# A change to a kernel

A Trainium2 kernel in raw Bass. Each change is traced through the code before it is run; then its result is given, and at the end why.

## The inputs

From the reference program:

~~~python
kernel_name = 'mk_prb_d4_jaxref_r8_775e81'
~~~

The reference program's inputs, by name, type and shape:

~~~text
L0_attn_inputs: float32 [16, 256, 128]
L0_attn_W_in: float32 [128, 512]
L0_attn_K_conv: float32 [4, 1, 256]
L0_attn_b_conv: float32 [256]
L0_attn_W_x: float32 [128, 96]
L0_attn_W_dt: float32 [64, 256]
L0_attn_b_dt: float32 [256]
L0_attn_A_log: float32 [256, 16]
L0_attn_D: float32 [256]
L0_attn_W_out: float32 [256, 128]
L0_attn_b_out: float32 [128]
L0_ffn_norm_weight: float32 [128]
L0_ffn_router_weight: float32 [16, 128]
L0_ffn_router_bias: float32 [16]
L0_ffn_fc1_weight: float32 [12, 512, 128]
L0_ffn_fc1_bias: float32 [12, 512]
L0_ffn_fc2_weight: float32 [12, 128, 512]
L0_ffn_fc2_bias: float32 [12, 128]
L0_ffn_constant_vectors: float32 [2, 128]
L1_attn_Wq: float32 [128, 128]
L1_attn_bq: float32 [128]
L1_attn_Wk: float32 [128, 128]
L1_attn_bk: float32 [128]
L1_attn_Wv: float32 [128, 128]
L1_attn_bv: float32 [128]
L1_attn_Wo: float32 [128, 128]
L1_attn_bo: float32 [128]
L1_ffn_w1: float32 [8, 352, 128]
L1_ffn_w2: float32 [8, 128, 352]
L1_ffn_w3: float32 [8, 352, 128]
L1_ffn_new_w1: float32 [1, 352, 128]
L1_ffn_new_w2: float32 [1, 128, 352]
L1_ffn_new_w3: float32 [1, 352, 128]
L1_ffn_gate_weight: float32 [8, 128]
L1_ffn_new_gate_weight: float32 [1, 128]
L1_ffn_gate_bias: float32 [1]
L2_attn_w_qkv: float32 [128, 384]
L2_attn_b_qkv: float32 [384]
L2_attn_a_q: float32 [8, 16]
L2_attn_b_q: float32 [16, 8]
L2_attn_a_v: float32 [8, 16]
L2_attn_b_v: float32 [16, 8]
L2_attn_w_proj: float32 [128, 128]
L2_attn_b_proj: float32 [128]
L2_ffn_ln_g: float32 [128]
L2_ffn_ln_b: float32 [128]
L2_ffn_attn_w: float32 [128, 128]
L2_ffn_attn_b: float32 [128]
L2_ffn_gate_w: float32 [128, 8]
L2_ffn_w1: float32 [8, 128, 512]
L2_ffn_b1: float32 [8, 512]
L2_ffn_w2: float32 [8, 512, 128]
L2_ffn_b2: float32 [8, 128]
L2_ffn_next_w: float32 [128, 128]
L2_ffn_next_b: float32 [128]
L3_attn_ln_g: float32 [128]
L3_attn_ln_b: float32 [128]
L3_attn_W_in: float32 [128, 640]
L3_attn_b_in: float32 [640]
L3_attn_W_out: float32 [256, 128]
L3_attn_b_out: float32 [128]
L3_attn_gamma_q: float32 [128]
L3_attn_beta_q: float32 [128]
L3_attn_gamma_k: float32 [128]
L3_attn_beta_k: float32 [128]
L3_ffn_wg: float32 [128, 8]
L3_ffn_w1: float32 [8, 128, 512]
L3_ffn_b1: float32 [8, 512]
L3_ffn_w2: float32 [8, 512, 128]
L3_ffn_b2: float32 [8, 128]
~~~

## The kernel

This version passes the check below. Parts that the changes do not touch are left out, as marked.

~~~python
from collections import namedtuple
from contextlib import ExitStack, contextmanager
import concourse.bass as bass
from concourse import mybir
F32 = mybir.dt.float32
BF16 = mybir.dt.bfloat16
I32 = mybir.dt.int32
ALU = mybir.AluOpType
ACT = mybir.ActivationFunctionType
AX_X = mybir.AxisListType.X
P = 128
D = 128
BATCH, T = 16, 256
N = BATCH * T
NT = N // P
QT = T // P
HEADS = 16
# ... lines 18 to 23 left out
DI, DS, DTR, TAPS = 256, 16, 64, 4
# ... lines 25 to 49 left out
def section(nc, title, *names):
    sems = [nc.alloc_semaphore(f"{title}_{n}") for n in names]
    with ExitStack() as ctx:
        def sb(name, shape, dt=F32):
            return ctx.enter_context(nc.sbuf_tensor(f"{title}_{name}", shape, dt))
# ... lines 55 to 59 left out
def setup(nc, g, t, x_in):
    with section(nc, "setup", "filled", "consts") as s, nc.Block() as block:
        @block.sync
        def _(sp):
# ... lines 64 to 68 left out
        def _(pool):
            for b, v in ((g.ident, 0.0), (g.ident_b, 0.0), (g.neg_b, 0.0), (g.ones_b, 1.0), (g.before, 0.0),
                         (g.ones_row, 1.0), (g.zeros, 0.0)):
                nc.gpsimd.memset(b[:], v).then_inc(s.filled, 1)
            nc.gpsimd.memset(g.blank[:], 0.0).then_inc(s.filled, 1)
            nc.gpsimd.memset(g.xn_row[:, :, D:ROW], 0.0).then_inc(s.filled, 1)
            pool.wait_ge(s.filled, 9)
# ... lines 76 to 87 left out
def normalise(nc, g, title, src, dst, dst_t, scale_col=None, bias_col=None, pool_job=None,
# ... lines 89 to 93 left out
    with section(nc, title, "cols_in", "stats_done", "aggr_done", "var_ready", "std_ready", "rstd_step", "xn_ready",
                 "turned", "t_ready", "job_done", "router_in", "router_scaled", "zeroed", "logits_done", "row_in", "r2_step",
                 "r2_sqrt", "xr_ready", "centre_set", "centred", "w_ready", *ROUTE, *MIX) as s:
        W = s.sb("router", [P, max(n_exp, 1)])
# ... lines 98 to 101 left out
        std = s.sb("std", [P, NT])
        rstd = g.rstd
        inv = s.sb("inv", [P, NT])
# ... lines 105 to 113 left out
        job = beside(s, s.sb) if beside else None
# ... lines 115 to 117 left out
        with nc.Block() as block:
            @block.sync
            def _(sp):
# ... lines 121 to 125 left out
                if router is not None:
                    sp.dma_start(W[:], router).then_inc(s.router_in, 16)
# ... lines 128 to 154 left out
            def _(pool):
# ... lines 156 to 160 left out
            def _(dve):
# ... lines 162 to 183 left out
                if router_scale is not None:
                    dve.wait_ge(s.router_in, 32)
                    nc.vector.tensor_scalar(W[:], W[:], wc[:, 0:1], None, ALU.mult).then_inc(s.router_scaled, 1)
# ... lines 187 to 203 left out
            def _(pe):
# ... lines 205 to 249 left out
            def _(act):
                def roots():
                    act.wait_ge(s.var_ready, 1)
                    nc.scalar.activation(std[:], rstd[:], ACT.Sqrt).then_inc(s.std_ready, 1)
# ... lines 254 to 264 left out
                for b in range(NT // G):
                    if raw and b == 2:
                        act.wait_ge(s.centred, 1)
                        nc.scalar.copy(W[:], g.ps[:, LB - 1, 0:n_exp]).then_inc(s.w_ready, 1)
# ... lines 269 to 291 left out
def second_root(nc, dve, step, root, var, std, inv, r2):
# ... lines 293 to 299 left out
    c.step(v.tensor_tensor(r2[:], var[:], inv[:], ALU.mult))
def second_factor(nc, g, dve, step, root, var, std, inv, r2):
    second_variance(nc, g, dve, step, var)
    second_root(nc, dve, step, root, var, std, inv, r2)
def mamba_front(nc, g, t, u, gate_d, delta, bc_d, r, disp, ybuf, scattered, f):
    SHIFTS = ((1, 0), (0, -1), (2, 1), (3, 2))
    AT_COUNT, AT_SIGMOID = 3, 3
    CH = 512
    NCH = N // CH
    W = 2 * DS
    FROM, BESIDE = 6, 5
    GROUP, LAG = 8, 8
    with section(nc, "front", *ROUTE, "xz_ready", "gate_ready", "gate_out0", "gate_out1", "act_done", "biased",
# ... lines 313 to 319 left out
        w_bc = s.sb("w_bc", [P, W])
        w_dt = s.sb("w_dt", [P, DI])
        b_dt = s.sb("b_dt", [P, DC])
        dtx = s.sb("dtx", [P, 2, CH])
        bc = s.sb("bc", [W, 2, CH])
        with ExitStack() as early:
            job = routing(nc, g, s, lambda name, shape, dt=F32: early.enter_context(
                nc.sbuf_tensor(f"route0_{name}", shape, dt)), t, "route0", E0, 2, CAP0, FIRST_MLP0, r, banks=(4, 5),
                scale=r.r2[:])
# ... lines 329 to 338 left out
        def cols(ch):
            return slice(ch * CH, (ch + 1) * CH)
        with nc.Block() as block:
            @block.sync
            def _(sp):
# ... lines 344 to 360 left out
                for ch in range(BESIDE, NCH):
                    store_rows(ch)
                for p in range(2):
                    sp.wait_ge(gate_out[p], BATCH // 2 * 16)
                    sp.wait_ge(bc_out[p], NCH // 2 * 16)
                sp.wait_ge(s.rows_set, 32)
            @block.gpsimd
            def _(pool):
# ... lines 369 to 387 left out
            def _(pe):
                def chunk(ch):
# ... lines 390 to 398 left out
                    nc.tensor.matmul(g.ps[0:W, bc_bank(ch), :], w_bc[:], x, start=True,
# ... lines 400 to 438 left out
            def _(act):
# ... lines 440 to 473 left out
                for ch in range(3, NCH):
# ... lines 475 to 480 left out
                logarithm(NCH - 1)
            @block.vector
            def _(dve):
                def take(ch):
# ... lines 485 to 489 left out
                    nc.vector.tensor_copy(bc[:, ch % 2], g.ps[0:W, bc_bank(ch), :]).then_inc(s.bc_done, 1)
# ... lines 491 to 531 left out
                for ch in range(2, NCH - 1):
# ... lines 533 to 535 left out
                finish(NCH - 1)
def mamba_scan(nc, g, t, u, gate_d, delta, bc_d, disp, ybuf, r, scattered, f):
# ... lines 538 to 543 left out
    RING, HELD, AHEAD, HELD_X = 3, 4, 3, 4
# ... lines 545 to 551 left out
    NGRP = NT // GRP
# ... lines 553 to 558 left out
    with section(nc, "scan", *names, "skip_made", "zeroed", "du_ready", "bu_made",
# ... lines 560 to 568 left out
        hc = s.sb("hc", [P, RING, DC, TT])
# ... lines 570 to 579 left out
        rows_in, stored = s.sems[:NGRP], (s.stored0, s.stored1)
# ... lines 581 to 600 left out
        with nc.Block() as block:
            @block.sync
            def _(sp):
# ... lines 604 to 626 left out
                def load_tokens(e):
                    if e >= HELD_X:
                        sp.wait_ge(stored[e % 2], ((e - HELD_X) // 2 + 1) * CT * 16)
# ... lines 630 to 644 left out
                for q in range(NQ):
# ... lines 646 to 658 left out
                    if q == Q_LOAD:
                        for p in range(2):
                            sp.wait_ge(stored[p], NE // 2 * CT * 16)
# ... lines 662 to 669 left out
            def _(pool):
# ... lines 671 to 674 left out
                def give_back(e, i):
# ... lines 676 to 678 left out
                    pool.indirect_dma_start(ybuf, bass.IndirectOffsetOnAxis(ap=place, axis=0), eyo[:, e % 2, i, :], None,
                                            bounds_check=ybuf.shape[0] - 1, oob_is_err=False).then_inc(stored[e % 2], 16)
# ... lines 681 to 706 left out
            def _(pe):
# ... lines 708 to 714 left out
                def sum_states(q, c):
                    if c == 0:
                        pe.wait_ge(s.hc_ready, q + 1)
                    nc.tensor.matmul(g.ps[:, Y0 + c, :], g.ident[:], hc[:, q % RING, c], start=False,
# ... lines 719 to 808 left out
            def _(act):
# ... lines 810 to 874 left out
            def _(dve):
# ... lines 876 to 882 left out
                def product(q):
                    dve.wait_ge(s.scan_done, q + 1)
                    dve.wait_ge(c_in[q % HELD], (q // HELD + 1) * 16)
                    if q >= RING:
                        dve.wait_ge(s.sum_done, (q - RING + 1) * DC)
                    v.tensor_tensor(hc[:, q % RING], decays(q), c_rows[:, q % HELD, None, :].to_broadcast([P, DC, TT]),
# ... lines 889 to 895 left out
                def take_result(e):
                    dve.wait_ge(s.y_ready, e + 1)
                    if e >= 2:
                        dve.wait_ge(stored[e % 2], e // 2 * CT * 16)
# ... lines 900 to 913 left out
def scatter(nc, pool, done, src, disp, r, top, tiles=range(NT)):
    for i in tiles:
        for k in range(top):
            pool.indirect_dma_start(disp, bass.IndirectOffsetOnAxis(ap=r.scat_i[:, k, i:i + 1], axis=0),
                                    src[:, i, :], None, bounds_check=disp.shape[0] - 1,
# ... lines 919 to 923 left out
def scatter_choice(nc, pool, done, disp, g, r, n):
    k, i = divmod(n, NT)
    pool.indirect_dma_start(disp, bass.IndirectOffsetOnAxis(ap=r.scat_i[:, k, i:i + 1], axis=0), g.xn_row[:, i, :], None,
                            bounds_check=disp.shape[0] - 1, oob_is_err=False).then_inc(done, 16)
def routing(nc, g, s, sb, t, title, n_exp, top, cap, first, r, banks=(1, 2), scale=None):
    E, K = n_exp, top
    LB, (POS, TOT) = 7, banks
    biased = title in ("route0", "route1")
    bias = r.bias if title == "route0" else sb("bias", [P, E])
# ... lines 933 to 963 left out
    def sync(sp):
        if title == "route1":
            sp.dma_start(bias[:], t["f1_gate_b"].to_broadcast([P, E])).then_inc(s.r_in, 16)
    def tensor(pe):
        pe.wait_ge(s.r_chosen, 1)
        ch = chosen[:].rearrange("p t e -> p (t e)")
        nc.tensor.matmul(g.ps[:, POS, 0:NT * E], g.before[:], ch, start=True, stop=True)
        nc.tensor.matmul(g.ps[:, TOT, 0:NT * E], g.ones_b[:], ch, start=True, stop=True).then_inc(s.r_pos, 1)
    def scalar(act):
        act.wait_ge(s.r_shift, 1)
        if title == "route0":
            nc.scalar.activation(val[:, 0, :], sm[:], ACT.Tanh, scale=0.5)
            nc.scalar.activation(val[:, 1, :], sm[:], ACT.Tanh, scale=-0.5).then_inc(s.r_exp, 1)
        else:
            nc.scalar.activation(p[:], lg[:], ACT.Sigmoid if title == "route1" else ACT.Exp
# ... lines 979 to 983 left out
    def vector_choice(dve):
# ... lines 985 to 987 left out
        if title == "route0":
# ... lines 989 to 1002 left out
        if biased:
            c.step(v.tensor_tensor(p[:] if title == "route0" else lg[:], lps, per_expert(bias[:]), ALU.add))
        if title == "route3":
            c.step(v.tensor_reduce(mx[:], lg[:], AX_X, ALU.max))
            c.step(v.tensor_tensor(lg[:], lg[:], per_token(mx[:]), ALU.subtract))
        if title != "route0":
            dve.sem_inc(s.r_shift, 1)
            dve.wait_ge(s.r_exp, 1)
        if title == "route3":
# ... lines 1012 to 1023 left out
        if title == "route0":
# ... lines 1025 to 1032 left out
    def vector_place(dve):
# ... lines 1034 to 1063 left out
        else:
# ... lines 1065 to 1079 left out
            if title == "route0":
# ... lines 1081 to 1108 left out
    job = Names()
    job.sync, job.tensor, job.scalar, job.vector, job.gpsimd = sync, tensor, scalar, vector, gpsimd
    job.vector_choice, job.vector_place = vector_choice, vector_place
    return job
def route_and_mix(nc, g, s, sb, t, r, k, in_done, m_out, later_loads):
    job = routing(nc, g, s, sb, t, "route1", E1, 2, None, 0, r, scale=g.rstd[:])
# ... lines 1115 to 1127 left out
def grouped(nc, g, s, sb, disp, ybuf, r, w13, w2):
# ... lines 1129 to 1137 left out
    stored = (s.stored0, s.stored1)
# ... lines 1139 to 1144 left out
    def sync(sp):
        for j in range(AHEAD1, NJ):
            sp.wait_ge(stored[j % 2], ((j - AHEAD1) // 2 + 1) * 16)
            load_tokens(sp, j)
# ... lines 1149 to 1213 left out
    def vector(dve):
# ... lines 1215 to 1228 left out
        def give(j):
# ... lines 1230 to 1233 left out
            if j >= 2:
                dve.wait_ge(stored[p], j // 2 * 16)
# ... lines 1236 to 1245 left out
    def gpsimd(pool):
        nc.gpsimd.memset(wc[:, :, :, H1:H1_WIDE], 0.0).then_inc(s.pads_set, 1)
        for j in range(NJ):
            pool.wait_ge(s.y_out, j + 1)
            pool.indirect_dma_start(ybuf, bass.IndirectOffsetOnAxis(ap=xin[:, j % AHEAD1, ID:ID + 1].bitcast(I32), axis=0),
                                    yo[:, j % 2, :], None, bounds_check=2 * N - 1,
                                    oob_is_err=False).then_inc(stored[j % 2], 16)
        for p in range(2):
            pool.wait_ge(stored[p], len(range(p, NJ, 2)) * 16)
    job = Names()
    job.sync, job.tensor, job.scalar, job.vector, job.gpsimd = sync, tensor, scalar, vector, gpsimd
    job.first_tokens = first_tokens
    return job
def layer1(nc, g, t, m_out):
    with ExitStack() as c:
        r = Names()
        r.rows_i = c.enter_context(nc.sbuf_tensor("rows1", [P, 2, NT], I32))
        r.scat_i = c.enter_context(nc.sbuf_tensor("places1", [P, 2, NT], I32))
        r.w = c.enter_context(nc.sbuf_tensor("w1", [P, 2, NT], F32))
        r.tile_e = c.enter_context(nc.sbuf_tensor("tile_e", [1, TILES1], I32))
# ... lines 1266 to 1269 left out
        m = c.enter_context(section(nc, "moe1", "scattered", "weights_in"))
        r.scattered, r.weights_in = m.scattered, m.weights_in
        w13 = c.enter_context(nc.sbuf_tensor("grouped_w13", [P, E1, 2 * H1], F32))
        w2 = c.enter_context(nc.sbuf_tensor("grouped_w2", [P, E1, len(H1_CUTS) * D], F32))
# ... lines 1274 to 1291 left out
def layer3(nc, g, t, out):
    with ExitStack() as c:
        r = Names()
        r.rows_i = c.enter_context(nc.sbuf_tensor("rows3", [P, 1, NT], I32))
        r.scat_i = c.enter_context(nc.sbuf_tensor("places3", [P, 1, NT], I32))
        r.w = c.enter_context(nc.sbuf_tensor("w3", [P, 1, NT], F32))
        disp = nc.dram_tensor("disp3", (E3 * CAP3, ROW), F32, kind="Internal").ap()
        ybuf = nc.dram_tensor("ybuf3", (N, D), F32, kind="Internal").ap()
        r.r2 = c.enter_context(nc.sbuf_tensor("factor3", [P, NT], F32))
        r.row = None
        gated_and_experts(nc, g, t, out, disp, ybuf, r)
def gated_and_experts(nc, g, t, out, disp, ybuf, r):
# ... lines 1304 to 1310 left out
    HELD = 3
    GRP = 4
    NGRP = NT // GRP
# ... lines 1314 to 1316 left out
    with section(nc, "gau", *ROUTE, *names, "w_in", "xs_ready", "turned", "xt_ready",
# ... lines 1318 to 1331 left out
        ex_in, ew_in, stored = (s.ex_in0, s.ex_in1, s.ex_in2), (s.ew_in0, s.ew_in1), (s.stored0, s.stored1)
# ... lines 1333 to 1343 left out
        job = routing(nc, g, s, s.sb, t, "route3", E3, 1, CAP3, 0, r, banks=(H_BANK, TY_BANK), scale=g.rstd[:])
        r2 = r.r2
# ... lines 1346 to 1370 left out
        with nc.Block() as block:
            @block.sync
            def _(sp):
# ... lines 1374 to 1376 left out
                def load_tokens(e):
                    if e >= HELD:
                        for p in range(2):
                            sp.wait_ge(stored[p], landed(p, e - HELD + 1))
# ... lines 1381 to 1390 left out
                for p in range(2):
                    sp.wait_ge(stored[p], landed(p, E3))
# ... lines 1393 to 1404 left out
            def _(pool):
# ... lines 1406 to 1411 left out
                for i in range(NT):
                    pool.indirect_dma_start(disp, bass.IndirectOffsetOnAxis(ap=r.scat_i[:, 0, i:i + 1], axis=0),
                                            g.xn_row[:, i, :], None, bounds_check=disp.shape[0] - 1,
# ... lines 1415 to 1417 left out
                for c in range(NC):
                    lo, n = CUTS[c % 2]
                    pool.wait_ge(s.y_out, c + 1)
                    for i in range(n):
                        place = exin[:, c // 2 % HELD, lo + i, ID:ID + 1].bitcast(I32)
                        pool.indirect_dma_start(ybuf, bass.IndirectOffsetOnAxis(ap=place, axis=0), eyo[:, c % 2, i, :],
                                                None, bounds_check=N - 1, oob_is_err=False).then_inc(stored[c % 2], 16)
            @block.tensor
            def _(pe):
# ... lines 1427 to 1554 left out
            def _(act):
                def scaled_rows(b):
# ... lines 1557 to 1560 left out
                    for i in range(QT):
                        tile = b * QT + i
                        ins = nc.scalar.activation(xs[:, b % 4, i, :], g.xn[:, tile, :], ACT.Copy,
                                                   scale=r2[:, tile:tile + 1])
# ... lines 1565 to 1630 left out
            def _(dve):
# ... lines 1632 to 1683 left out
                def take_result(c):
# ... lines 1685 to 1688 left out
                    if c >= 2:
                        dve.wait_ge(stored[c % 2], landed(c % 2, c // 2))
# ... lines 1691 to 1716 left out
                        add(b)
                    take_result(c - 1)
                    for n in combined_at(step):
                        combine(n)
                for n in range(NGRP):
                    if combine_step(n) >= STEPS:
# ... lines 1723 to 1748 stand in the diff
        for ch in range(NCH - PB, NCH):
            chunk_stored(eng, ch)
    def tensor(pe, beside):
        def product(ch, m):
            if not 0 <= ch < NCH:
                return
            if ch >= BANKS:
                pe.wait_ge((s.p_low_q, s.p_low_k)[m], ch - BANKS + 1)
            nc.tensor.matmul(bank(ch, m), w[:, m, :], g.xn_t[:, ch * CH:(ch + 1) * CH], start=True,
                             stop=True).then_inc((s.p_yq, s.p_yk)[m], 1)
        def subtract_high(ch):
            if not 0 <= ch < NCH:
                return
            for m, high, left in ((0, s.p_high_q, s.p_rem_q), (1, s.p_high_k, s.p_rem_k)):
                pe.wait_ge(high, ch + 1)
                nc.tensor.matmul(bank(ch, m), g.neg_b[:], parts[:, ch % PB, HIGH[m]], start=False,
                                 stop=True, skip_group_check=True).then_inc(left, 1)
        def subtract_mid(ch):
            if not 0 <= ch < NCH:
                return
            for m, mid, left in ((0, s.p_mid_q, s.p_last_q), (1, s.p_mid_k, s.p_last_k)):
                pe.wait_ge(mid, ch + 1)
                nc.tensor.matmul(bank(ch, m), g.neg_b[:], parts[:, ch % PB, MID[m]], start=False,
                                 stop=True, skip_group_check=True).then_inc(left, 1)
        pe.wait_ge(s.p_w_in, 64)
        for ch in range(NCH + 2):
# ... lines 1775 to 1778 left out
            if ch >= NCH - 1:
                beside(ch - NCH + 1)
        pe.wait_ge(s.p_low_q, NCH)
        pe.wait_ge(s.p_low_k, NCH)
    def vector(dve, beside):
        def take(ch, ready, part, done):
            if not 0 <= ch < NCH:
                return
            dve.wait_ge(ready, ch + 1)
            if part is HIGH and ch >= PB:
                dve.wait_ge(stored[ch % PB], ch // PB * 32)
            nc.vector.tensor_scalar(parts[:, ch % PB, part[0]], bank(ch, 0), b[:, 0:1], None, ALU.add).then_inc(done, 1)
        dve.wait_ge(s.p_w_in, 64)
        for ch in range(NCH + 2):
            take(ch, s.p_yq, HIGH, s.p_high_q)
            take(ch - 2, s.p_last_q, LOW, s.p_low_q)
            take(ch - 1, s.p_rem_q, MID, s.p_mid_q)
            if ch >= NCH - 1:
                beside(ch - NCH + 1)
    def scalar(act):
        def take(ch, ready, part, done):
            if not 0 <= ch < NCH:
                return
            act.wait_ge(ready, ch + 1)
            if part is HIGH and ch >= PB:
                act.wait_ge(stored[ch % PB], ch // PB * 32)
            nc.scalar.activation(parts[:, ch % PB, part[1]], bank(ch, 1), ACT.Identity, bias=b[:, 1:2]).then_inc(done, 1)
        act.wait_ge(s.p_w_in, 64)
        for ch in range(NCH + 2):
            take(ch - 2, s.p_last_k, LOW, s.p_low_k)
# ... lines 1809 to 1815 stand in the diff
              ybuf=None, r=None, dense=None):
    PAIRS = HEADS // 2
    NP = BATCH * PAIRS
    NG = HEADS // 4
    LEAD = 12
    RING = 4
    BUFS = 4
    KR, KM = 48, 50
    HR = P // 2
    W = 3 * P if causal else 2 * T
# ... lines 1826 to 1829 left out
    FILLS = BUFS + 3
    MID = (6 if moe else 4) * PAIRS
    GRP = 4
    NGRP = NT // GRP
    FIRST_GRP = MID // PAIRS // 2
    NCH = N // 512
# ... lines 1836 to 1840 left out
    if dense:
        names += ["fc_in", "fw_in0", "fw_in1", "f_r2", "f_sqrt", "f_xs", "f_turned", "f_x2", "f_att", "f_xa", "f_up", "f_act",
                  "f_y", "f_yt", "f_z", "f_zb", "f_zg", "f_added"]
    with section(nc, title, *names, *PROJECT, "w_in", "filled", "ones_set", "consts", "biased", "qk_in0", "qk_in1", "qk_in2", "qk_in3",
# ... lines 1845 to 1851 left out
        qs = s.sb("qs", [P, BUFS, PAIRS, T], BF16)
        ks = s.sb("ks", [P, BUFS, PAIRS, T], BF16)
        vx = s.sb("vx", [P, 2, QT, HEADS, P // 4])
        mb = s.sb("mb", [P, 2, PAIRS, 2 * (3 if causal else 2)])
# ... lines 1856 to 1860 left out
        mx_in = (s.mx_in0, s.mx_in1)
        gathered = s.sems[:NGRP]
        p_w = s.sb("p_w", [P, 2, D])
        p_b = s.sb("p_b", [P, 2])
        def weights(sp):
            for i in range(2):
                sp.dma_start(p_w[:, i, :], project[2 * i]).then_inc(s.p_w_in, 16)
                sp.dma_start(p_b[:, i:i + 1], project[2 * i + 1]).then_inc(s.p_w_in, 16)
            for dst, src in ((bo_s, bo), (wv_s, wv), (wo_s, wo), (bv_s, bv)):
                sp.dma_start(dst[:], src).then_inc(s.w_in, 16)
        def load_half(sp, b, half):
            tok, p, at = slice(b * T, (b + 1) * T), b % BUFS, half * HR
            for row, n in ((0, 3), (3, 2), (5, 1)):
                sp.dma_start(qs[at + row * HD:at + (row + n) * HD, p], q_parts[
# ... lines 1875 to 1883 stand in the diff
            nc.gpsimd.memset(mb[:], 0.0).then_inc(s.filled, 1)
            for p in range(2):
                nc.gpsimd.memset(vx[:, p], 0.0).then_inc(s.filled, 1)
            n_consts = 0
            if causal:
                for c in (half_eye, ahead_k, ahead_q):
                    nc.gpsimd.memset(c[:], 0.0).then_inc(s.consts, 1)
# ... lines 1891 to 1897 left out
                        nc.gpsimd.affine_select(out=k, in_=k, compare_op=ALU.is_ge, fill=-1e30, base=h * HR,
                                                pattern=[[-1, P]], channel_multiplier=1).then_inc(s.consts, 1)
                        nc.gpsimd.affine_select(out=q, in_=q, compare_op=ALU.is_ge, fill=-1e30, base=-h * HR,
                                                pattern=[[1, P]], channel_multiplier=-1).then_inc(s.consts, 1)
                        n_consts += 3
                pool.wait_ge(s.consts, n_consts)
            pool.wait_ge(s.filled, FILLS)
# ... lines 1905 to 1927 stand in the diff
            return 2 * i % 3
        steps = range(-LEAD, NP + PAIRS)
        def top(eng, b):
            eng.wait_ge(s.mt_ready, b + 1)
            for half in range(2):
                eng.dma_start(qs[half * HR + KR:half * HR + KM, b % BUFS],
                              mt[half * 2 * PAIRS:(half + 1) * 2 * PAIRS, b % 2, :]).then_inc(mx_in[b % 2], 16)
        with nc.Block() as block:
            @block.sync
            def _(sp):
                def load(b):
                    if b % 2 == 0:
# ... lines 1940 to 1951 stand in the diff
                        job.first_tokens(sp)
                    if b + BUFS < BATCH:
                        sp.wait_ge(s.s_ready, (b + 1) * PAIRS)
                        load(b + BUFS)
                    if (moe or dense) and (b + 1) * PAIRS == MID:
                        job.sync(sp)
            @block.gpsimd
            def _(pool):
# ... lines 1960 to 1980 left out
                        if j < FIRST_GRP:
                            pool.wait_ge(s.out_done, 2 * j + h + 1)
                        nc.gpsimd.tensor_tensor(g.x[:, tiles, :], g.x[:, tiles, :], result_rows[0][:, tiles, :],
                                                ALU.add).then_inc(s.combined, 1)
                if dense:
                    pool.wait_ge(s.w_in, 64)
                    pool.wait_ge(s.p_low_q, NCH)
# ... lines 1988 to 1993 stand in the diff
                        i, (k, tile) = n // 2, divmod(n, NT)
                        if n % 2 == 0:
                            if 1 <= i < NCH:
                                pool.wait_ge(s.p_low_q, i)
                            elif NCH <= i < NCH + LEAD // 3:
                                pool.wait_ge(s.m_taken, 3 * (i - NCH + 1))
                            elif i >= NCH + LEAD // 3:
                                pool.wait_ge(s.p_ready, 2 * (i - NCH - LEAD // 3) + 1)
                        if tile == 0:
                            mark(k)
                        if n == 2 * NCH:
                            pool.wait_ge(s.w_in, 64)
                        pool.indirect_dma_start(disp, bass.IndirectOffsetOnAxis(ap=r.scat_i[:, k, tile:tile + 1], axis=0),
                                                g.xn_row[:, tile, :], None, bounds_check=disp.shape[0] - 1,
                                                oob_is_err=False).then_inc(r.scattered, 16)
                        if 2 * NCH <= n < 2 * NCH + NT:
                            add_bias(n - 2 * NCH)
# ... lines 2011 to 2021 left out
            def _(pe):
                def maximum(i):
                    b, j = divmod(i, PAIRS)
# ... lines 2025 to 2048 left out
                def scores(i):
                    b, j = divmod(i, PAIRS)
                    p = b % BUFS
                    if j == 0:
                        pe.wait_ge(mx_in[b % 2], (b // 2 + 1) * 32)
# ... lines 2054 to 2073 left out
                def values(gi, k):
                    b, jg = divmod(gi, NG)
# ... lines 2076 to 2082 left out
                    for r in range(4):
                        i, half = 2 * gi + r // 2, r % 2
                        ins = nc.tensor.matmul(g.ps[r * 32:(r + 1) * 32, O_BANK, q0:T],
                                               vx[:, b % 2, k, 4 * jg + r, :],
                                               pr[:, i % RING, half, k * T:k * T + T - q0],
# ... lines 2088 to 2090 left out
                def turn_outputs(b, q):
                    pe.wait_ge(s.o_taken, (b + 1) * NG)
# ... lines 2093 to 2098 left out
                    for gi in range(NG):
                        ins = nc.tensor.transpose(g.ps[:, MISC, gi * P:(gi + 1) * P],
                                                  ot[:, b % 2, gi, q * P:(q + 1) * P], g.ident[:])
                    ins.then_inc(s.ot_turned, 1)
                def turn_back(b):
                    pe.wait_ge(s.n_done, 2 * b + 2)
                    for q in range(QT):
                        ins = nc.tensor.transpose(g.ps[:, MISC, q * P:(q + 1) * P], on[:, q, :], g.ident[:])
                    ins.then_inc(s.back_turned, 1)
                def turn_maximum(b):
# ... lines 2109 to 2113 left out
                    for q in range(QT):
                        ins = nc.tensor.matmul(g.ps[0:4 * PAIRS, MISC, q * P:(q + 1) * P],
                                               m2[:, q].rearrange("p g a j -> p (g a j)"), g.ident_b[:],
# ... lines 2117 to 2125 left out
                def project_out(b):
                    pe.wait_ge(s.back_done, b + 1)
                    pe.wait_ge(s.vx_ready, min(b + 3, BATCH))
                    for q in range(QT):
                        ins = nc.tensor.matmul(g.ps[:, MISC, q * D:(q + 1) * D], on_t[:, q * P:(q + 1) * P], wo_s[:],
# ... lines 2131 to 2134 left out
                parts.tensor(pe, maximum)
                for step in steps:
                    b, j = divmod(step, PAIRS)
                    if (moe or dense) and step == MID:
# ... lines 2139 to 2141 left out
                        pe.wait_ge(s.out_done, MID // PAIRS - 1)
# ... lines 2143 to 2145 left out
                    if step + LEAD == PAIRS:
# ... lines 2147 to 2162 left out
            def _(act):
                if dense:
                    job.root(act)
                parts.scalar(act)
                nc.scalar.preload_act_table(ACT.Exp)
                def exponent(i):
                    act.wait_ge(s.s_ready, i + 1)
                    if i >= RING:
                        act.wait_ge(s.pv_done, i // 2 - 1)
                    at = 2 * s_slot(i)
                    nc.scalar.activation(pr[:, i % RING], g.ps[:, at:at + 2, 0:W], ACT.Exp,
                                         scale=scale).then_inc(s.p_ready, 1)
                def take_outputs(gi):
                    act.wait_ge(s.pv_done, gi + 1)
                    nc.scalar.copy(ot[:, gi // NG % 2, gi % NG, :], g.ps[:, O_BANK, 0:T]).then_inc(s.o_taken, 1)
                for step in steps:
                    b, j = divmod(step, PAIRS)
                    if 4 <= step <= NP + 2 and step % 2 == 0:
                        take_outputs(step // 2 - 2)
# ... lines 2182 to 2187 stand in the diff
                        act.wait_ge(s.back_turned, b)
                        nc.scalar.copy(on_t[:], g.ps[:, MISC, 0:T]).then_inc(s.back_done, 1)
                    if 0 <= b + 1 < BATCH and j == TURN:
                        act.wait_ge(s.turned_nm, b + 2)
                        if b >= 1:
                            act.wait_ge(mx_in[(b + 1) % 2], (b - 1) // 2 * 32 + 32)
# ... lines 2194 to 2200 stand in the diff
                if dense:
                    job.variance(dve)
                dve.wait_ge(s.w_in, 64)
                def reduce(i):
                    b, j = divmod(i, PAIRS)
                    dve.wait_ge(s.m_ready, i + 1)
                    at = 2 * m_slot(i)
                    if causal:
                        v.tensor_reduce(mb[:, b % 2, j, :].rearrange("p (g n) -> p g n", g=2),
                                        g.ps[:, at:at + 2, 0:W].rearrange("p g (n k) -> p g n k", k=P),
# ... lines 2211 to 2215 left out
                def split_maximum(b):
                    c = Chain(dve, s.m_step, b * (3 if causal else 1))
                    dve.wait_ge(s.m_taken, (b + 1) * PAIRS)
# ... lines 2219 to 2225 left out
                    c.step(v.tensor_copy(m2[:, :, :, 0, :], found.rearrange("p j g n -> p n g j")))
                    v.tensor_tensor(m2[:, :, :, 1, :], found.rearrange("p j g n -> p n g j"), m2[:, :, :, 0, :],
                                    ALU.subtract).then_inc(s.nm_ready, 1)
                def normal(b, q):
# ... lines 2230 to 2233 left out
                    v.reciprocal(rc[:, q, :], o[:, :, HD]).then_inc(s.r_step, 1)
                    dve.wait_ge(s.r_step, 2 * b + q + 1)
                    v.tensor_tensor(on[:, q, :].rearrange("p (h d) -> p h d", d=HD), o[:, :, 0:HD],
                                    rc[:, q, :, None].to_broadcast([P, HEADS, HD]), ALU.mult).then_inc(s.n_done, 1)
                parts.vector(dve, reduce)
                for step in steps:
                    b, j = divmod(step, PAIRS)
                    if dense and step == 0:
                        job.factor(dve)
                    if (moe or dense) and step == MID:
                        dve.wait_ge(s.out_done, MID // PAIRS - 1)
                        job.vector(dve)
                    if BESIDE <= step + LEAD < NP:
                        reduce(step + LEAD)
                        if (step + LEAD) % PAIRS == PAIRS - 1:
                            split_maximum((step + LEAD) // PAIRS)
                    if b >= 1 and j in (OT0, OT1):
                        normal(b - 1, j - OT0)
                    if 0 <= b + 1 < BATCH and j == VALUES:
                        dve.wait_ge(s.v_ready, b + 2)
                        v.tensor_tensor(vx[:, (b + 1) % 2, :, :, 0:HD],
                                        g.ps[:, MISC, 0:QT * D].rearrange("p (k h d) -> p k h d", k=QT, h=HEADS),
                                        bv_s[:, None, :].to_broadcast([P, QT, D]).rearrange(
                                            "p k (h d) -> p k h d", h=HEADS), ALU.add).then_inc(s.vx_ready, 1)
                    if b >= 1 and j == OUT:
# ... lines 2259 to 2262 left out
                        if dense and step >= MID:
# ... lines 2264 to 2317 left out
    job = Names()
    job.products, job.tensor, job.first, job.last = product, tensor, first, last
    return job
def attn2(nc, g, t, m):
    qp = nc.dram_tensor("q2_parts", (3, D, N), BF16, kind="Internal").ap()
    kp = nc.dram_tensor("k2_parts", (3, D, N), BF16, kind="Internal").ap()
    def prologue(loads, fill):
# ... lines 2325 to 2332 stand in the diff
    W2, B1, B2, WN = FC * P, 2 * FC * P, 2 * FC * P + FC, 2 * FC * P + FC + 1
    H_BANK, A_BANK, Y_BANK, T_BANK, Z_BANK = 0, 4, 5, 6, 7
    w = sb("fw", [P, 2, WN])
    ht = sb("ht", [P, FC, C])
    aw = sb("aw", [P, D])
    nw = sb("nw", [P, D])
    ab = sb("ab", [P, 1])
# ... lines 2340 to 2349 stand in the diff
    yt = sb("yt", [P, C])
    zb = sb("zb", [P, C])
    z = sb("z", [P, C])
    w_in = (s.fw_in0, s.fw_in1)
    def tiles(e):
        return (2 * e, 2 * e + 1, NT // 2 + 2 * e, NT // 2 + 2 * e + 1)
    def run_of(ap, e):
# ... lines 2357 to 2365 left out
    def sync(sp):
        for e in range(2, E2):
            sp.wait_ge(s.f_yt, e - 1)
            load_weights(sp, e)
    def root(act):
        act.wait_ge(s.f_r2, 3)
        nc.scalar.activation(std[:], var[:], ACT.Sqrt).then_inc(s.f_sqrt, 1)
    def variance(dve):
        second_variance(nc, g, dve, s.f_r2, var)
    def factor(dve):
        second_root(nc, dve, s.f_r2, s.f_sqrt, var, std, inv, r2)
    def gpsimd(pool):
        pool.wait_ge(s.f_r2, 8)
        for e in range(E2):
            for i, tile in enumerate(tiles(e)):
                ins = nc.gpsimd.tensor_scalar(xs[:, e, i, :], g.xn[:, tile, :], r2[:, tile:tile + 1], None, ALU.mult)
# ... lines 2382 to 2513 left out
    job = Names()
    job.weights, job.sync, job.gpsimd, job.tensor, job.scalar, job.vector = weights, sync, gpsimd, tensor, scalar, vector
    job.root, job.variance, job.factor = root, variance, factor
    return job
def layer0(nc, g, t, x_in):
    with ExitStack() as l:
# ... lines 2520 to 2524 left out
        m = l.enter_context(section(nc, "moe0", "scattered", "taps_in", "taps_scaled", "scan_in", "bias_in"))
        u = l.enter_context(nc.sbuf_tensor("u", [P, DC, N], F32))
        delta = l.enter_context(nc.sbuf_tensor("delta", [P, DC, N], F32))
        r = Names()
        r.const_w = l.enter_context(nc.sbuf_tensor("const_w0", [P, 2, NT], F32))
        r.scat_i = l.enter_context(nc.sbuf_tensor("places0", [P, 2, NT], I32))
        r.w = l.enter_context(nc.sbuf_tensor("w0", [P, 2, NT], F32))
        r.r2 = l.enter_context(nc.sbuf_tensor("factor0", [P, NT], F32))
        r.row = t["f0_norm"].to_broadcast([P, D])
        r.bias = l.enter_context(nc.sbuf_tensor("router_bias0", [P, E0], F32))
# ... lines 2535 to 2537 left out
        f.a_neg = l.enter_context(nc.sbuf_tensor("a_neg", [P, DC, DS], F32))
        f.d_col = l.enter_context(nc.sbuf_tensor("d_col", [P, DC], F32))
        f.near_last = l.enter_context(nc.sbuf_tensor("near_last", [P, NT - ADDED_IN_FRONT, D], F32))
        f.w_out = l.enter_context(nc.sbuf_tensor("w_out_m", [P, DC, D], F32))
        with ExitStack() as c:
            f.bc = c.enter_context(nc.sbuf_tensor("b_conv", [P, DC], F32))
            f.w = c.enter_context(nc.sbuf_tensor("w_in_sb", [P, 2 * DI], F32))
            f.wk = c.enter_context(nc.sbuf_tensor("w_taps", [P, TAPS, DI], F32))
# ... lines 2546 to 2560 left out
def program(nc, t, out):
    with ExitStack() as ctx:
        def sb(name, shape, dt=F32):
            return ctx.enter_context(nc.sbuf_tensor(name, shape, dt))
        g = Names()
        g.ps = ctx.enter_context(nc.psum_tensor("banks", [P, 8, 512], F32))
# ... lines 2567 to 2574 left out
        g.before = sb("before", [P, P], BF16)
# ... lines 2576 to 2582 left out
        with section(nc, "load", "x_in0", "x_in1", "x_in2", "x_in3") as s:
# ... lines 2584 to 2588 left out
def layouts(i):
# ... lines 2590 to 2607 left out
    def pack(w1, b1, w2, b2):
        w1, b1, w2, b2 = (np.asarray(a) for a in (w1, b1, w2, b2))
        e, _, f = w1.shape
# ... lines 2611 to 2627 left out
    by_d = np.arange(D).reshape(HEADS // 2, 2, HD).transpose(2, 1, 0).ravel()
# ... lines 2629 to 2639 left out
    for m, order in (("q", by_d), ("v", np.arange(D))):
        a, b = np.asarray(i["L2_attn_a_" + m]), np.asarray(i["L2_attn_b_" + m])
        rank = a.shape[1]
        big_a = np.zeros((HEADS, rank, HEADS, HD), a.dtype)
        big_b = np.zeros((HEADS, rank, HEADS, HD), b.dtype)
        for h in range(HEADS):
# ... lines 2646 to 2666 left out
def kernel(**inputs):
# ... lines 2668 to 2672 left out
    t = {name: nc.dram_tensor(name, a.shape, mybir.dt.from_np(a.dtype), kind="ExternalInput").ap()
# ... lines 2674 to 2678 left out
~~~

## The check

Each version is built for the chip and then run in the instruction-level simulator with its race detector on. The run must end, and the outputs must be finite and agree with the reference within bounds. A version can fail by a data race, a semaphore race, a deadlock, NaN or inf, wrong values, a read of memory that it has not written, or a refusal by the build. The simulator fills memory that was never written with NaN and refuses most reads of bytes that still belong to an earlier tile. The race detector takes semaphore waits and drains, with what follows from them, as order. Queue order serves between TensorE's matmuls and transposes, except in the row-tile case below; on another engine it does not order a compute instruction's write after an earlier compute instruction's read, whatever the distance. It also counts as data races, when nothing orders them, two engines on one PSUM bank and 32-partition quadrant, reads included; two matmuls from different row tiles of one tiling mode into one bank and quadrant; and two Pool instructions in which different Q7 cores both read or both write the same 16 partitions, the cores being counted from each operand's start partition. A wait on an engine's compute instruction covers its earlier compute instructions. Most reads of SBUF or PSUM bytes last written under another tensor's name are refused, padding included.

## Change 1, to the kernel above

~~~diff
--- before.py
+++ after.py
@@ -1723,26 +1723,21 @@
                         combine(n)
 PROJECT = ("p_w_in", "p_yq", "p_yk", "p_high_q", "p_high_k", "p_rem_q", "p_rem_k", "p_mid_q", "p_mid_k", "p_last_q",
            "p_last_k", "p_low_q", "p_low_k", "p_stored0", "p_stored1", "p_stored2",
-           "p_stored3")
-def projections(nc, g, s, sb, w, b, q_parts, k_parts, early_load):
+           "p_stored3", "p_stored4", "p_stored5", "p_stored6")
+def projections(nc, g, s, sb, w, b, q_parts, k_parts):
     CH = 512
     NCH = N // CH
-    EARLY, PB, BANKS = 1, 4, 3
+    PB, BANKS = 7, 3
     parts = sb("p_parts", [P, PB, 6, CH], BF16)
-    stored = (s.p_stored0, s.p_stored1, s.p_stored2, s.p_stored3)
+    stored = (s.p_stored0, s.p_stored1, s.p_stored2, s.p_stored3, s.p_stored4, s.p_stored5, s.p_stored6)
     HIGH, MID, LOW = (0, 5), (1, 4), (2, 3)
     def bank(ch, m):
         return g.ps[:, 2 * (ch % BANKS) + m, :]
-    def sync(sp):
-        for ch in range(NCH):
-            for m, out, low in ((0, q_parts, s.p_low_q), (1, k_parts, s.p_low_k)):
-                sp.wait_ge(low, ch + 1)
-                sp.dma_start(out[:, :, ch * CH:(ch + 1) * CH].rearrange("a r t -> r a t"),
-                             parts[:, ch % PB, 3 * m:3 * m + 3]).then_inc(stored[ch % PB], 16)
-            if ch == EARLY:
-                sp.wait_ge(stored[0], 32)
-            if EARLY <= ch < EARLY + 4:
-                early_load(sp, (ch - EARLY) // 2, (ch - EARLY) % 2)
+    def store(sp, ch):
+        for m, out, low in ((0, q_parts, s.p_low_q), (1, k_parts, s.p_low_k)):
+            sp.wait_ge(low, ch + 1)
+            sp.dma_start(out[:, :, ch * CH:(ch + 1) * CH].rearrange("a r t -> r a t"),
+                         parts[:, ch % PB, 3 * m:3 * m + 3]).then_inc(stored[ch % PB], 16)
     def chunk_stored(eng, ch):
         eng.wait_ge(stored[ch % PB], (ch // PB + 1) * 32)
     def all_stored(eng):
@@ -1809,7 +1804,7 @@
             take(ch, s.p_yk, HIGH, s.p_high_k)
             take(ch - 1, s.p_rem_k, MID, s.p_mid_k)
     job = Names()
-    job.sync, job.tensor, job.vector, job.scalar = sync, tensor, vector, scalar
+    job.store, job.tensor, job.vector, job.scalar = store, tensor, vector, scalar
     job.chunk_stored, job.all_stored = chunk_stored, all_stored
     return job
 def attention(nc, g, title, prologue, project, wv, bv, wo, bo, q_parts, k_parts, causal, scale, moe=None, disp=None,
@@ -1875,9 +1870,6 @@
                     0:n, :, tok].rearrange("a (d g j) t -> g (a d) j t", g=2, j=PAIRS)[half]).then_inc(qk_in[p], 16)
                 sp.dma_start(ks[at + row * HD:at + (row + n) * HD, p], k_parts[
                     3 - n:3, :, tok].rearrange("a (d g j) t -> g (a d) j t", g=2, j=PAIRS)[half]).then_inc(qk_in[p], 16)
-        def early_load(sp, b, half):
-            sp.wait_ge(s.filled, FILLS)
-            load_half(sp, b, half)
         def fill(pool):
             for p in range(BUFS):
                 nc.gpsimd.memset(ks[:, p], -1.0).then_inc(s.filled, 1)
@@ -1905,23 +1897,25 @@
             nc.gpsimd.memset(vx[:, :, :, :, HD:HD + 1], 1.0).then_inc(s.ones_set, 1)
             pool.wait_ge(s.ones_set, 1)
         prologue(weights, fill)
-        m = s.sb("m", [P, PAIRS, 2, QT])
-        m2 = s.sb("m2", [P, QT, 2, 2, PAIRS], BF16)
-        mt = s.sb("mt", [4 * PAIRS, 2, T], BF16)
-        with ExitStack() as early:
-            parts = projections(nc, g, s, lambda name, shape, dt=F32: early.enter_context(
-                nc.sbuf_tensor(f"{title}_{name}", shape, dt)), p_w, p_b, q_parts, k_parts, early_load)
         pr = s.sb("pr", [P, RING, 2, W])
         ot = s.sb("ot", [P, 2, NG, T])
         rc = s.sb("rc", [P, 2, HEADS])
         on = s.sb("on", [P, QT, D])
         on_t = s.sb("on_t", [P, T])
+        m = s.sb("m", [P, PAIRS, 2, QT])
+        if dense:
+            roots = [s.sb(n, [P, NT]) for n in ("var", "std", "inv", "r2")]
+        m2 = s.sb("m2", [P, QT, 2, 2, PAIRS], BF16)
+        mt = s.sb("mt", [4 * PAIRS, 2, T], BF16)
+        with ExitStack() as early:
+            parts = projections(nc, g, s, lambda name, shape, dt=F32: early.enter_context(
+                nc.sbuf_tensor(f"{title}_{name}", shape, dt)), p_w, p_b, q_parts, k_parts)
         if moe:
             gb = s.sb("gb", [P, NT, D])
             result_rows = (g.xn, gb)
             job = moe(s, s.sb)
         if dense:
-            job = dense(s, s.sb)
+            job = dense(s, s.sb, roots)
         def m_slot(i):
             return 3 if i < BESIDE else (2 * (i - LEAD) + 1) % 3
         def s_slot(i):
@@ -1940,12 +1934,19 @@
                         parts.chunk_stored(sp, b // 2)
                     for half in range(2):
                         load_half(sp, b, half)
-                parts.sync(sp)
+                sp.wait_ge(s.filled, FILLS)
+                parts.store(sp, 0)
+                load(0)
+                load(1)
+                for ch in range(1, 4):
+                    parts.store(sp, ch)
                 load(2)
+                sp.wait_ge(mx_in[0], 32)
+                for ch in range(4, NCH):
+                    parts.store(sp, ch)
+                load(3)
                 for b in range(BATCH - 1):
                     top(sp, b + 1)
-                    if b == 0:
-                        load(3)
                     if b == 2 and dense:
                         job.weights(sp)
                     if moe and (b + 1) * PAIRS == MID:
@@ -1988,6 +1989,7 @@
                     for i in range(0, NT, 2):
                         nc.gpsimd.tensor_tensor(g.x[:, i:i + 2, :], g.x[:, i:i + 2, :],
                                                 bo_s[:, None, :].to_broadcast([P, 2, D]), ALU.add).then_inc(s.biased, 2)
+                    parts.all_stored(pool)
                     job.gpsimd(pool)
                 if moe:
                     for n in range(2 * NT):
@@ -2182,6 +2184,8 @@
                     if (moe or dense) and step == MID:
                         job.scalar(act)
                         nc.scalar.preload_act_table(ACT.Exp)
+                    if step == PAIRS:
+                        parts.all_stored(act)
                     if 0 <= step < NP:
                         exponent(step)
                     if b >= 1 and j == BACK:
@@ -2194,7 +2198,6 @@
                         nc.scalar.copy(mt[:, (b + 1) % 2, :], g.ps[0:4 * PAIRS, MISC, 0:T]).then_inc(s.mt_ready, 1)
                         if b == -1:
                             top(act, 0)
-                            parts.all_stored(act)
             @block.vector
             def _(dve):
                 v = nc.vector
@@ -2325,8 +2328,8 @@
         normalise(nc, g, "norm2", g.x, g.xn, g.xn_t, prefetch=loads, pool_job=lambda pool, rows_done: fill(pool))
     attention(nc, g, "att2", prologue, (m.wq[:], m.bq[:], t["a2_wk"], t["a2_bk"]), m.wv[:], m.bv[:], t["a2_wo"],
               t["a2_bo"].to_broadcast([P, D]), qp, kp, False, HD ** -0.5,
-              dense=lambda s, sb: dense_experts(nc, g, s, sb, t))
-def dense_experts(nc, g, s, sb, t):
+              dense=lambda s, sb, roots: dense_experts(nc, g, s, sb, t, roots))
+def dense_experts(nc, g, s, sb, t, roots):
     MB, RUN = 2, N // 2 // E2
     C = MB * RUN
     CT = C // P
@@ -2340,10 +2343,7 @@
     nb = sb("nb", [P, D])
     ln_g = sb("ln_g", [P, 1])
     ln_b = sb("ln_b", [P, 1])
-    var = sb("var", [P, NT])
-    std = sb("std", [P, NT])
-    inv = sb("inv", [P, NT])
-    r2 = sb("r2", [P, NT])
+    var, std, inv, r2 = roots
     xs = sb("xs", [P, E2, CT, D])
     x2 = sb("x2_t", [P, 2, C])
     xa = sb("xa", [P, 2, C])
~~~

### Trace

1. Inventory.
- Hunk 1: `PB` goes 4 to 7, semaphores `p_stored4..6` are added, `parts` becomes [P,7,6,512] BF16, and `sync(sp)` becomes `store(sp, ch)`. `EARLY` and the early loads leave.
- Hunk 2: the job exports `store`.
- Hunk 3: `early_load` leaves.
- Hunk 4: `pr`, `ot`, `rc`, `on`, `on_t` are allocated before `parts`. `roots` (var, std, inv, r2) are too. Only `gb` and the moe or dense tensors can now lie over `parts`.
- Hunk 5: the sync queue gets a new order, with a wait on `mx_in[0]` and `load(3)` before the first `top(sp, 1)`.
- Hunk 6: Pool gets `all_stored` before the dense `job.gpsimd`.
- Hunks 7 and 8: ScalarE's `all_stored` moves from b == -1 to step == PAIRS.
- Hunks 9 to 11: `dense_experts` takes `roots`.

2. Ring of `parts`. NCH = 4096/512 = 8. Chunks 0 to 6 use slots 0 to 6, and chunk 7 uses slot 0. The HIGH take of chunk 7 waits `stored[0]` >= 7//7*32 = 32 on VectorE and on ScalarE, which is both stores of chunk 0. Chunks 0 to 6 skip the wait on fresh slots. `chunk_stored(7)` asks stored[0] >= 64. `all_stored` runs ch 1 to 7: stored[1..6] >= 32 and stored[0] >= 64. Every store is covered.

3. Can a different increment meet `stored[0] >= 32`? Chunk 0 gives exactly 32. Chunk 7's q store waits `p_low_q` >= 8, which follows VectorE's own wait for 32. The sync queue has also seen 32 in `load(0)`, and its later `mx_in[0]` wait follows ScalarE's whole projection. No increment of chunk 7 can stand in for one of chunk 0. The Trainium skill (DMA page) warns about two DMAs in flight on one semaphore; here only the full sum of both stores is waited for.

4. DRAM order for the loads. `load(0)` runs `chunk_stored(sp, 0)`, so stored[0] >= 32 before tokens 0 to 511 are read; `load(1)` reads tokens 256 to 511 of the same chunk. `load(2)` waits stored[1] >= 32 after stores 1 to 3, and `load(3)` is the second half of chunk 1. Later, load(8) waits chunk 4 (stored[4] >= 32), and load(14) waits chunk 7 (stored[0] >= 64). The fill wait is FILLS = BUFS + 3 = 7: four `ks` memsets, one `mb`, two `vx`. It now stands before `load(0)`. `load(3)` fills buffer 3 for the first time, so no reader needs to be awaited.

5. Does `sp.wait_ge(mx_in[0], 32)` close a cycle? Stores 4 to 7 stand behind it. The increments come from `top(act, 0)`: two DMAs of 16. ScalarE reaches it after `parts.scalar`. That needs chunks 0 to 7 projected, and chunk 7 needs only stored[0] >= 32, which is issued first. With the old PB of 4, chunk 4 would have needed store 0 and chunk 7 store 3; now only store 0 counts. TensorE's `product(ch)` waits on `p_low`, never on a store.

6. Continuing to b = -1: `top(act, 0)` follows `turned_nm` >= 1, which needs `split_maximum(0)` and so maxima 0 to 7. At step s TensorE and VectorE run pair s + 12. Steps -8 to -1 cover pairs 4 to 11, thus batches 0 and 1, and `load(0)` and `load(1)` are already queued. Pair 16, the first of batch 2, belongs to step 4, and `load(2)` stands before the new wait anyway. The `beside` calls 0, 1, 2 need batch 0 only, with `load(0)` gated by chunk 0. The value projection and its `bv_s` addition use `xn_t` and weights, not the stores. The suspicion of a deadlock closes: nothing printed on that path needs stores 4 to 7. The bodies of `maximum` and `turn_maximum` are partly left out.

7. `mx_in[0]` count: only `top(act, 0)` can have added to it by then, since `top(sp, 2)` comes later on the same queue. The wait is met by one set of increments.

8. After the wait: stores 4 to 7, `load(3)`, then `top(sp, 1)` waiting `mt_ready` >= 2. ScalarE's copy for batch 1 happens at b = 0, before step 8. The new ScalarE `all_stored` is at step 8, and the sync queue has no need of step 8 to issue stores 4 to 7. No cycle there. TensorE's need of batch 3 comes at step 12, later than `load(3)`.

9. Who writes over `parts` now? `pr`, `ot`, `rc`, `on` and `on_t` are outside its lifetime, so the early exponents 0 to 7 may run with stores pending. `m`, `m2` and `mt` are also outside. For the dense block, `job.variance(dve)` and `job.root(act)` run before or during the projection, and `factor` at step 0. Their operands var, std, inv, r2 are `roots`, allocated before `parts` and still alive. `second_variance` takes only `var`. This question closes with `var, std, inv, r2 = roots`.

10. Pool writes `xs` in the dense job, possibly while stores run. `parts.all_stored(pool)` stands before `job.gpsimd(pool)`. The stores follow `p_low_q` and `p_low_k`, which follow TensorE's reads of HIGH and MID and the takes, so all accessors are ordered. Does Pool's wait starve anyone? Its `biased` increments are already issued, and `job.gpsimd` waits `f_r2` >= 8 from step 0 in any case. Consumers of `f_xs` start at MID = 32. No cycle.

11. `job.weights(sp)` at b == 2 follows `top(sp, 3)`, which waits `mt_ready` >= 4. ScalarE makes that copy at b = 2, after its step 8 with `all_stored`. The fw loads are ordered behind every store. The dense compute jobs run at step 32, behind `p_ready` and `out_done` chains that descend from ScalarE's step 8.

12. The moe block. `first_tokens(sp)` runs at b = 5, after `mt_ready` and after `s_ready` >= 40 from the previous trip, both behind step 8. Pool's scatter loop waits `p_ready` up to 2*(31-12)+1 = 39; from i = 16 it is already 9, the exponent behind `all_stored`. The scatter itself reads `g.xn_row`, outside `parts`. The gathers into `gb` and the `wc` pad memset belong to the later job; the lines of the gathers and the call are left out, but results exist only after MID = 48. TensorE, VectorE and ScalarE jobs start at MID as well.

13. Reads of foreign bytes: `pr`, `ot`, `on` and the rest keep their writers, now merely at other addresses. Each slot of `parts` gets HIGH, MID and LOW for q and k, planes 0 to 5, before the store reads them. Operands stay in the same memories and dtypes; no new engine instruction exists, only waits and moved DMAs.

14. Space. `parts` grows from 24,576 to 43,008 bytes per partition and no longer shares with `pr` to `on_t` (22,656 bytes in the causal block). In the dense block `xs` alone is 16,384 and `x2`, `xa`, `yt`, `zb`, `z` add 14,336; with `fw` and `ht` the peak is likely set by the experts, as before. In the moe block `gb` is 16,384 and the grouped buffers' sizes are left out, beside resident `grouped_w13` and `grouped_w2`. The total cannot be formed. Three more semaphores must fit too; the full list is not printed either.

15. Weighing. Queue order, ring counts and reuse all close. The riskiest new access is Pool's write of `xs` over `parts`, closed by `parts.all_stored(pool)`; the riskiest new wait is `mx_in[0]` before stores 4 to 7, closed by PB = 7, which leaves chunk 7 dependent on store 0 only. What remains is the unprovable space in the moe block. The forecast is that the version passes.

Verdict before the run: it passes the check (chance of passing: 84 in 100).

### Result

The version passed the check. It also gave the right result on a Trainium2 chip.

## Why change 1 passed

A near version failed with a data race:

~~~text
RaceCondition: Single-core race (core 0)
WRITE(att2_inv) without proper synchronization with prior op READ(att2_p_parts) that updates att2_p_stored2 to 32, but this WRITE only waited on att2_p_stored2 >= 0 since its last clear or decrement (56 increments before that are not counted). The prior op is SDMA packets on HWDGE queue of SP (qSPDynamicHW) engines 0,1,2,3,4,5,6,7,8,9,10,11,12,13,14,15 (#721 on engine 0).
[cut]
~~~

From that version to this one:

~~~diff
--- before.py
+++ after.py
@@ -1904,4 +1904,6 @@
         on_t = s.sb("on_t", [P, T])
         m = s.sb("m", [P, PAIRS, 2, QT])
+        if dense:
+            roots = [s.sb(n, [P, NT]) for n in ("var", "std", "inv", "r2")]
         m2 = s.sb("m2", [P, QT, 2, 2, PAIRS], BF16)
         mt = s.sb("mt", [4 * PAIRS, 2, T], BF16)
@@ -1914,5 +1916,5 @@
             job = moe(s, s.sb)
         if dense:
-            job = dense(s, s.sb)
+            job = dense(s, s.sb, roots)
         def m_slot(i):
             return 3 if i < BESIDE else (2 * (i - LEAD) + 1) % 3
@@ -1988,4 +1990,5 @@
                         nc.gpsimd.tensor_tensor(g.x[:, i:i + 2, :], g.x[:, i:i + 2, :],
                                                 bo_s[:, None, :].to_broadcast([P, 2, D]), ALU.add).then_inc(s.biased, 2)
+                    parts.all_stored(pool)
                     job.gpsimd(pool)
                 if moe:
@@ -2326,6 +2329,6 @@
     attention(nc, g, "att2", prologue, (m.wq[:], m.bq[:], t["a2_wk"], t["a2_bk"]), m.wv[:], m.bv[:], t["a2_wo"],
               t["a2_bo"].to_broadcast([P, D]), qp, kp, False, HD ** -0.5,
-              dense=lambda s, sb: dense_experts(nc, g, s, sb, t))
-def dense_experts(nc, g, s, sb, t):
+              dense=lambda s, sb, roots: dense_experts(nc, g, s, sb, t, roots))
+def dense_experts(nc, g, s, sb, t, roots):
     MB, RUN = 2, N // 2 // E2
     C = MB * RUN
@@ -2341,8 +2344,5 @@
     ln_g = sb("ln_g", [P, 1])
     ln_b = sb("ln_b", [P, 1])
-    var = sb("var", [P, NT])
-    std = sb("std", [P, NT])
-    inv = sb("inv", [P, NT])
-    r2 = sb("r2", [P, NT])
+    var, std, inv, r2 = roots
     xs = sb("xs", [P, E2, CT, D])
     x2 = sb("x2_t", [P, 2, C])
~~~

`parts` is freed when its `ExitStack` ends, so anything allocated afterwards can lie over it while SP-queue stores still read it. The easiest break is the second-root scratch. VectorE runs `job.factor(dve)` at `step == 0`, while the `all_stored` waits are ScalarE's at `step == PAIRS` and Pool's before `job.gpsimd(pool)`. VectorE waits on no chunk-2 store before that point.

The line that keeps it right is `roots = [s.sb(n, [P, NT]) for n in ("var", "std", "inv", "r2")]`. It stands before `parts` and is handed through to `var, std, inv, r2 = roots`, so these bytes are never part of `parts`.

The near version allocated the four inside `dense_experts`, after `parts` had gone. Its message names that pair: a write of `att2_inv` against an SP-queue DMA read of `att2_p_parts` that brings `att2_p_stored2` to 32, the write having waited only on >= 0. The writer is likely in `second_root`, whose body is partly left out.

Pool's later `xs` writes can still lie over `parts`; `parts.all_stored(pool)` orders them. No run shows a version without that wait alone.

The rule comes from the message and the check: a compute engine's write needs a semaphore wait covering an earlier SP-queue DMA read of the same bytes. The DMA page agrees that only the full count shows completion.

The trace in hindsight. The forecast was right. Step 9 decided it: it placed `factor` at step 0 and closed the question with `var, std, inv, r2 = roots`, the difference behind the near version's failure. Step 15 ranked `xs` as the riskiest access, which the near run's message does not name.

Step 1 is false in "Hunks 9 to 11": the diff has 10 hunks, so the `dense_experts` side of the roots change is hunks 9 and 10. Step 15 credits `PB = 7` for closing the cycle at the `mx_in[0]` wait, but stores 0 to 3 stand before that wait, so with `PB` = 4 chunks 4 to 7 would have needed only stores already issued. The queue order closes it for either value.

Steps 6, 12 and 14 rested partly on left-out lines (`maximum`, `turn_maximum`, the gathers, the grouped buffer sizes). The pass settles that both blocks fit, that the semaphores suffice and that the `mx_in[0]` wait before stores 4 to 7 does not deadlock.

To carry over. When a scoped buffer read by SP-queue DMA gets a longer life or a later completion wait, check each tensor allocated after its scope, the DMA loads into it included: each compute engine's first write to those bytes must be ordered, by its engine's own wait or a chain of waits, behind every store that reads them, unless the tensor is kept off those bytes, for example by being allocated before the buffer.
